# A change to a kernel

A Trainium2 kernel in Tile. Each change is traced through the code before it is run; then its result is given, and at the end why.

## The inputs

The reference program's inputs, by name, type and shape:

~~~text
x: float32 [16, 256, 256]
ctx_1024: float32 [16, 120, 256]
L0_attn_W_KQV: float32 [768, 256]
L0_attn_W_O: float32 [256, 256]
L0_xattn_Wq: float32 [256, 256]
L0_xattn_bq: float32 [256]
L0_xattn_Wk: float32 [256, 256]
L0_xattn_bk: float32 [256]
L0_xattn_Wv: float32 [256, 256]
L0_xattn_bv: float32 [256]
L0_xattn_Wo: float32 [256, 256]
L0_xattn_bo: float32 [256]
L0_ffn_Wq: float32 [256, 512]
L0_ffn_bq: float32 [512]
L0_ffn_K1: float32 [64, 32]
L0_ffn_K2: float32 [64, 32]
L0_ffn_W_up: float32 [16384, 256]
L0_ffn_W_down: float32 [16384, 256]
L1_attn_ocr_context: float32 [4, 512, 256]
L1_attn_Wq: float32 [256, 256]
L1_attn_bq: float32 [256]
L1_attn_Wk: float32 [256, 256]
L1_attn_bk: float32 [256]
L1_attn_Wv: float32 [256, 256]
L1_attn_bv: float32 [256]
L1_attn_Wo: float32 [256, 256]
L1_attn_bo: float32 [256]
L1_attn_ocr_bias: float32 [256]
L1_xattn_w_cq: float32 [256]
L1_xattn_b_cq: float32 []
L1_xattn_w_c: float32 [256]
L1_xattn_b_c: float32 []
L1_xattn_w_q: float32 [256]
L1_xattn_b_q: float32 []
L1_xattn_W_l: float32 [256, 1024]
L1_xattn_b_l: float32 [256]
L1_ffn_W1: float32 [8, 256, 1024]
L1_ffn_b1: float32 [8, 1024]
L1_ffn_W2: float32 [8, 1024, 256]
L1_ffn_b2: float32 [8, 256]
L1_ffn_Wr: float32 [256, 8]
L1_ffn_br: float32 [8]
~~~

## The kernel

This version passes the check below. Parts that the changes do not touch are left out, as marked.

~~~python
import math
from contextlib import ExitStack
from collections import deque
from itertools import zip_longest
import concourse.bass as bass
import concourse.tile as tile
from concourse import mybir
from concourse._compat import with_exitstack
from concourse.masks import make_identity
F32 = mybir.dt.float32
U32 = mybir.dt.uint32
AF = mybir.ActivationFunctionType
ALU = mybir.AluOpType
AX = mybir.AxisListType
PSUM = bass.MemoryType.PSUM
P = 128
D = 256
S = 256
NH = 16
DH = 16
HG, HR = 4, 32
NQ = 120
EPS = 1e-5
NEG = -1.0e30
LOWEST = -3.0e38
PH, PK, PT = 8, 64, 10
PS = 13
HS = PH * PS
NHI, NLO = 128, 32
NE, FF = 8, 1024
R_W, R_FIRST, R_TOKEN, RW = 256, 258, 259, 260
WX = 2 * FF + FF // P + FF // P * D
C_XBQ, C_XBK, C_PBQ, C_ABQ, C_OCR, C_ABK, C_XBV, C_ABV, C_WCQ, C_WC, C_WQ = 0, 4, 8, 12, 16, 20, 24, 26, 28, 30, 32
N_COLV = C_WQ + 2
R_XBO, R_ABO, R_BL, R_BR, R_SC = 0, 256, 512, 768, 776
N_ROWV = R_SC + 3
@with_exitstack
def tile_decoder(ctx: ExitStack, tc: tile.TileContext, a: dict, out: bass.AP, last: int = 6):
    nc = tc.nc
    B = a["x"].shape[0]
    NT = 2 * B
    CAP = B * S
    serial = [0]
    def T(pool, shape, tag, dt=F32, bufs=None):
        serial[0] += 1
        return pool.tile(shape, dt, tag=tag, name=f"{tag}_{serial[0]}", bufs=bufs)
    def pool(stack, name, bufs=1, space=None):
        kw = {} if space is None else {"space": space}
        return stack.enter_context(tc.tile_pool(name=name, bufs=bufs, **kw))
    cst = pool(ctx, "cst")
    xt = []
    for b in range(B):
        t = T(cst, [P, 2, D], f"x{b}")
        nc.sync.dma_start(t, a["x"][b].rearrange("(t p) d -> p t d", p=P))
        xt.append(t)
    ident = T(cst, [P, P], "ident")
    make_identity(nc, ident)
    colv = T(cst, [P, N_COLV], "colv")
    nc.scalar.dma_start(colv, a["colv"])
    rowv = T(cst, [1, N_ROWV - R_BR], "rowv")
    nc.scalar.dma_start(rowv, a["rowv"][:, R_BR:N_ROWV])
    ones = T(cst, [1, P], "ones")
    nc.vector.memset(ones, 1.0)
    eps = T(cst, [P, 1], "eps")
    nc.vector.memset(eps, EPS)
    mv = T(cst, [P, NT, 2], "mv")
    rstd = T(cst, [P, NT], "rstd")
    def col(c, n=1):
        return colv[:, c : c + n]
    def row(c, n):
        return rowv[:, c - R_BR : c - R_BR + n]
    def long_row(pool_, c):
        t = T(pool_, [1, D], "long_row")
        nc.scalar.dma_start(t, a["rowv"][:, c : c + D])
        return t
    def moments(wk, b):
        for t in range(2):
            st = T(wk, [P, 6], "bnst")
            nc.vector.bn_stats(st, xt[b][:, t, :])
            nc.vector.bn_aggr(mv[:, 2 * b + t, :], st)
    def normalized(wk, b, bufs=None):
        xn = T(wk, [P, 2, D], "xn", bufs=bufs)
        for t in range(2):
            i = 2 * b + t
            nc.vector.tensor_scalar(
                xn[:, t, :], xt[b][:, t, :], mv[:, i, 0:1], rstd[:, i : i + 1], ALU.subtract, ALU.mult
            )
        return xn
    def fresh(wk, b, group=4, bufs=None, known=False):
        if b % group == 0:
            ts = range(2 * b, 2 * (b + group))
            if not known:
                for k in range(b, b + group):
                    moments(wk, k)
            std = T(wk, [P, 2 * group], f"std{group}")
            nc.scalar.activation(std, mv[:, ts.start : ts.stop, 1], AF.Sqrt, bias=eps)
            nc.vector.reciprocal(rstd[:, ts.start : ts.stop], std)
        return normalized(wk, b, bufs)
    def transposed(ps, xn, dst):
        pt = T(ps, [P, 2, 2, P], "t1")
        for dc in range(2):
            for t in range(2):
                nc.tensor.transpose(pt[:, dc, t, :], xn[:, t, dc * P : (dc + 1) * P], ident)
        nc.scalar.copy(dst, pt.rearrange("p c t n -> p c (t n)"))
    def project(o, w, c0, n, rhs, stop=True):
        for dc in range(2):
            nc.tensor.matmul(o, lhsT=w[:, dc, c0 : c0 + n], rhs=rhs[:, dc, :], start=dc == 0, stop=stop and dc == 1)
    def project_rows(o, xT, tok, w, c0, n, bias=None):
        nr = o.shape[0]
        if bias is not None:
            nc.tensor.matmul(o, lhsT=ones[:, 0:nr], rhs=bias, start=True, stop=False)
        for dc in range(2):
            nc.tensor.matmul(
                o, lhsT=xT[:, dc, tok], rhs=w[:, dc, c0 : c0 + n], start=bias is None and dc == 0, stop=dc == 1
            )
    def run(stages, n, gap, joint=(2, 3), side=None):
        with tc.manual_schedule(engines={mybir.EngineType.PE}):
            for v in range(n + len(stages) - 1):
                going = {i: stage(v - i) for i, stage in enumerate(stages) if 0 <= v - i < n}
                pairs = [going.pop(i) for i in joint if i in going]
                others = deque(going.values())
                def others_go(k):
                    while k and others:
                        g = others.popleft()
                        if next(g, 0) is None:
                            others.append(g)
                            k -= 1
                others_go(2)
                held = []
                for g in pairs:
                    step = next(g)
                    while step is None:
                        others_go(1)
                        step = next(g)
                    held.append(step)
                while held:
                    others_go(gap(v))
                    for pair in zip_longest(*(mms for mms, _ in held)):
                        for mm in pair:
                            if mm is not None:
                                mm()
                    for _, after in held:
                        after()
                    if side is not None and v >= side[0]:
                        next(side[1], None)
                    held = [step for step in (next(g, None) for g in pairs) if step is not None]
                others_go(-1)
    class Attention:
        abufs = 4
        def __init__(self, pools, prepare, ready, kts, causal=None, band=None, qbias=None, w=None, badd=None, then=None):
            self.wk, self.ps, self.psa, self.psb = pools
            self.prepare_, self.ready_, self.kts, self.causal, self.band = prepare, ready, kts, causal, band
            self.qbias, self.w, self.badd, self.then = qbias, w, badd, then
            self.c = {}
        def stages(self):
            return [self.prepare, self.ready, self.maxima, self.weigh, self.values, self.finish]
        def prepare(self, b):
            c = self.c[b] = {}
            yield from self.prepare_(b, c)
            nc.gpsimd.memset(c["q"][:, :, :, DH : DH + 1], 0.0)
            if self.badd is not None:
                nc.gpsimd.tensor_tensor(xt[b], xt[b], self.badd.unsqueeze(1).to_broadcast([P, 2, D]), ALU.add)
        def ready(self, b):
            c = self.c[b]
            yield from self.ready_(b, c)
            if "kT" not in c:
                c["kT"] = T(self.wk, [P, HG, S], "kT", bufs=3)
                yield from self.turned(c["kT"], c["k"])
            c["qT"] = T(self.wk, [P, HG, S], "qT", bufs=2)
            yield from self.turned(c["qT"], c["q"], self.qbias)
        def turned(self, dst, src, bias=None):
            for gp in range(0, HG, 2):
                pt = T(self.ps, [P, 2, 2, P], "t1")
                for g in range(2):
                    for t in range(2):
                        h = HG * (gp + g)
                        nc.tensor.transpose(
                            pt[:, g, t, :], src[:, t, h : h + HG, :].rearrange("p h r -> p (h r)"), ident
                        )
                pf = pt.rearrange("p g t n -> p g (t n)")
                if bias is None:
                    nc.scalar.copy(dst[:, gp : gp + 2, :], pf)
                else:
                    for g in range(2):
                        nc.scalar.activation(
                            dst[:, gp + g, :], pf[:, g, :], AF.Identity, bias=bias[:, gp + g : gp + g + 1]
                        )
                yield
        def scores(self, sc, lhs, ls, rhs, rs, g0, ng, rp):
            def one(r, g):
                rows_ = slice(HR * (rp + r), HR * (rp + r + 1))
                nc.tensor.matmul(
                    sc[0 : ls.stop - ls.start, r, g, 0 : rs.stop - rs.start],
                    lhsT=lhs[rows_, g0 + g, ls],
                    rhs=rhs[rows_, g0 + g, rs],
                    start=True,
                    stop=True,
                )
            return [lambda r=r, g=g: one(r, g) for g in range(ng) for r in range(2)]
        def maxima(self, b):
            c, wk = self.c[b], self.wk
            qT = c["qT"]
            for qt in range(2):
                qs = slice(qt * P, (qt + 1) * P)
                nk = sum(kn for k0, kn, q0 in self.kts if q0 < (qt + 1) * P)
                ng = 4 if nk <= P else 2
                for g0 in range(0, HG, ng):
                    for rp in (0, 2):
                        sc = T(self.psa, [P, 2, ng, 512 // ng], "sa")
                        mms = self.scores(sc, qT, qs, c["kT"], slice(0, nk), g0, ng, rp)
                        to = c["q"][:, qt, HG * g0 : HG * (g0 + ng), DH].rearrange("p (g r) -> p r g", r=HG)
                        to = to[:, rp : rp + 2, :]
                        def after(sc=sc, to=to, nk=nk, ng=ng):
                            if self.causal is None:
                                nc.vector.tensor_reduce(to, sc[:, :, :, 0:nk], AX.X, ALU.max)
                                return
                            own = T(wk, [P, 2, ng, P], "own", bufs=1)
                            for r in range(2):
                                nc.vector.tensor_tensor(
                                    own[:, r],
                                    sc[:, r, :, nk - P : nk],
                                    self.causal.unsqueeze(1).to_broadcast([P, ng, P]),
                                    ALU.add,
                                )
                            if nk == P:
                                nc.vector.tensor_reduce(to, own, AX.X, ALU.max)
                                return
                            m = T(wk, [P, 2, 2, ng], "m2")
                            nc.vector.tensor_reduce(m[:, 0], sc[:, :, :, 0 : nk - P], AX.X, ALU.max)
                            nc.vector.tensor_reduce(m[:, 1], own, AX.X, ALU.max)
                            nc.vector.tensor_tensor(to, m[:, 0], m[:, 1], ALU.max)
                        yield mms, after
        def weigh(self, b):
            c, wk = self.c[b], self.wk
            qmT = T(wk, [P, HG, S], "qmT")
            yield from self.turned(qmT, c["q"], self.qbias)
            c["pT"] = {}
            per = max(512 // (S - q0) for k0, kn, q0 in self.kts)
            for gp in range(0, HG, per):
                for kt in reversed(range(len(self.kts))):
                    k0, kn, q0 = self.kts[kt]
                    nq = S - q0
                    ng = 512 // nq
                    for g0 in range(gp, gp + per, ng):
                        for rp in (2, 0):
                            sc = T(self.psb, [P, 2, ng, nq], "sb")
                            mms = self.scores(sc, c["kT"], slice(k0, k0 + kn), qmT, slice(q0, S), g0, ng, rp)
                            pT = T(wk, [P, 2, ng, nq], "pT", bufs=self.pbufs)
                            for g in range(ng):
                                c["pT"][kt, g0 + g, rp] = pT, g
                            def after(sc=sc, pT=pT, kt=kt, kn=kn, ng=ng):
                                nc.scalar.activation(pT[0:kn], sc[0:kn], AF.Exp, scale=1.0 / math.sqrt(DH))
                                if self.causal is not None:
                                    own = pT[:, :, :, 0:P]
                                    nc.gpsimd.affine_select(
                                        own, own, pattern=[[0, 2], [0, ng], [1, P]], compare_op=ALU.is_ge, fill=0.0,
                                        base=0, channel_multiplier=-1,
                                    )
                                if self.band is not None:
                                    q1, n = self.band[kt]
                                    for r in range(2):
                                        own = pT[:, r, :, q1 : q1 + n]
                                        nc.gpsimd.tensor_tensor(
                                            own, own, self.bandf[:, kt, 0:n].unsqueeze(1).to_broadcast([P, ng, n]),
                                            ALU.mult,
                                        )
                            yield mms, after
        def values(self, b):
            c, wk, ps = self.c[b], self.wk, self.ps
            oS = T(wk, [P, HG, S], "oS", bufs=1)
            for g0 in range(0, HG, 2):
                oT = T(ps, [P, 2, S], "t2")
                for g in range(2):
                    for qt in range(2):
                        kts = [kt for kt in range(len(self.kts)) if self.kts[kt][2] <= qt * P]
                        for kt in kts:
                            k0, kn, q0 = self.kts[kt]
                            for r in range(HG):
                                pT, i = c["pT"][kt, g0 + g, r // 2 * 2]
                                nc.tensor.matmul(
                                    oT[HR * r : HR * (r + 1), g, qt * P : (qt + 1) * P],
                                    lhsT=c["v"][0:kn, kt, HG * (g0 + g) + r, :],
                                    rhs=pT[0:kn, r % 2, i, qt * P - q0 : (qt + 1) * P - q0],
                                    start=kt == kts[0],
                                    stop=kt == kts[-1],
                                )
                    yield
                nc.scalar.copy(oS[:, g0 : g0 + 2, :], oT)
                yield
            for t in range(2):
                ts = slice(t * P, (t + 1) * P)
                o = T(ps, [P, NH, HR], "t2")
                for g in range(HG):
                    nc.tensor.transpose(
                        o[:, HG * g : HG * (g + 1), :].rearrange("p h r -> p (h r)"), oS[:, g, ts], ident
                    )
                rs = T(wk, [P, NH], "rs")
                nc.vector.reciprocal(rs, o[:, :, DH])
                ao = T(wk, [P, NH, DH], "ao", bufs=self.abufs)
                nc.vector.tensor_tensor(ao, o[:, :, 0:DH], rs.unsqueeze(2).to_broadcast([P, NH, DH]), ALU.mult)
                c["ao", t] = ao
                yield
        def finish(self, b):
            c, wk, ps = self.c[b], self.wk, self.ps
            for t in range(2):
                aof = c["ao", t].rearrange("p h d -> p (h d)")
                pt = T(ps, [P, 2, P], "t2")
                for k in range(2):
                    nc.tensor.transpose(pt[:, k, :], aof[:, k * P : (k + 1) * P], ident)
                aoT = T(wk, [P, 2, P], "aoT")
                nc.scalar.copy(aoT, pt)
                c["aoT", t] = aoT
                yield
            for t in range(2):
                y = T(ps, [P, D], "t2")
                project_rows(y, c["aoT", t], slice(0, P), self.w, 0, D)
                nc.vector.tensor_add(xt[b][:, t, :], xt[b][:, t, :], y)
                yield
            if self.then is not None:
                self.then(b)
            del self.c[b]
    def ringed(pool_, shape, tag, n, value):
        ring = []
        for i in range(n):
            t = T(pool_, shape, f"{tag}{i}")
            nc.gpsimd.memset(t, value)
            ring.append(t)
        return ring
    def folded(st_pool, ps, w, bv, bo):
        bvb = T(st_pool, [P, 2, P], "bvb")
        nc.vector.tensor_copy(bvb, col(bv, 2).unsqueeze(2).to_broadcast([P, 2, P]))
        pb = T(ps, [P, D], "t1")
        for c in range(2):
            nc.tensor.matmul(pb, lhsT=bvb[:, c, :], rhs=w[:, c, :], start=c == 0, stop=False)
        nc.tensor.matmul(pb, lhsT=ones, rhs=long_row(st_pool, bo), start=False, stop=True)
        r = T(st_pool, [P, D], "brow")
        nc.vector.tensor_copy(r, pb)
        return r
    def done():
        for b in range(B):
            nc.sync.dma_start(out[b * S : (b + 1) * S, :].rearrange("(t p) d -> p t d", p=P), xt[b])
    rows = T(pool(ctx, "dr", 1, bass.MemoryType.DRAM), [NE * CAP, RW], "rows")
    EARLY = 3
# ... lines 344 to 350 left out
    shift = T(w0, [P, NT], "shift")
    for u in range(EARLY):
        units[u] = {"unit": u, "xnT": T(w0, [P, 2, P], f"xnT{u}")}
    found = [(T(w0, [P, 2 * PH, 16], f"v{i}"), T(w0, [P, 2 * PH, 16], f"vi{i}", U32)) for i in range(EARLY)]
    def scaling(us):
        nc.scalar.activation(rstd[:, us], mv[:, us, 1], AF.Sqrt, bias=eps)
        nc.vector.reciprocal(rstd[:, us], rstd[:, us])
        nc.vector.scalar_tensor_tensor(shift[:, us], mv[:, us, 0], -1.0, rstd[:, us], ALU.mult, ALU.mult)
    def front(u, res, wk, ps, psb, qtag=("qT",)):
        b, t = divmod(u, 2)
        xn = T(wk, [P, D], "xn", bufs=1)
# ... lines 362 to 369 left out
        yield
        pq = T(*psb(4, P))
        for c in range(4):
            project(pq[:, c, :], wq, c * P, P, xnT)
# ... lines 374 to 376 left out
        yield
        sc = res["sc"] = res.get("sc") or T(wk, [P, 2 * PH, PK], "sc", bufs=2)
        for c in range(0, 4, 2):
            pS = T(*psb(2, 2 * P))
            for k in range(2):
                nc.tensor.matmul(pS[:, k, :], lhsT=qT[:, c + k, :], rhs=keys12, start=True, stop=True)
            nc.scalar.copy(sc[:, 4 * c : 4 * c + 8, :].rearrange("p (c n) k -> p c (n k)", c=2), pS)
            yield
    def lists(res, wk, finer=False):
        sc = res["sc"]
        v, vi = res["v"], res["vi"] = found[res["unit"] % len(found)]
        for g0 in range(0, 2 * PH, 2):
            gs = (g0, g0 + 1)
            scratch = [T(wk, [P, PK], "scratch", bufs=2 if finer else 4) for _ in gs]
            for g in gs:
                nc.vector.max(out=v[:, g, 0:8], in_=sc[:, g, :])
            for g in gs:
                nc.vector.max_index(out=vi[:, g, 0:8], in_max=v[:, g, 0:8], in_values=sc[:, g, :])
            for g in gs:
                nc.vector.match_replace(
                    out=scratch[g - g0], in_to_replace=v[:, g, 0:8], in_values=sc[:, g, :], imm_value=LOWEST
                )
            if finer:
# ... lines 400 to 405 left out
    with ExitStack() as st:
# ... lines 407 to 427 left out
        AHEAD = 8
        items = [(0, b) for b in range(AHEAD)]
        for b in range(B):
            items.append((1, b))
            if b + AHEAD < B:
                items.append((0, b + AHEAD))
        place = {item: n for n, item in enumerate(items)}
        def self_prepare(b, c):
            xnT = T(wk, [P, 2, S], "xnT", bufs=1)
            transposed(ps, fresh(wk, b, bufs=1), xnT)
            yield
            k, q, v = c["k"], c["q"], c["v"] = ks[b % 2], qs[place[0, b] % 4], vs[place[0, b] % 5]
            for t in range(2):
                ts = slice(t * P, (t + 1) * P)
                pp = T(ps, [P, 2 * NH, 2, half], "t1")
                project_rows(pp.rearrange("p h s d -> p (h s d)"), xnT, ts, wa, 0, 2 * D)
                ra = T(wk, [P, 2 * NH, 2, half], "ra", bufs=1)
                rb = T(wk, [P, 2 * NH, 2, half], "rb", bufs=1)
                nc.vector.tensor_tensor(
                    ra.rearrange("p h s d -> p (h s) d"),
                    pp.rearrange("p h s d -> p (h s) d"),
                    rope[:, t, 0:1, :].to_broadcast([P, 4 * NH, half]),
                    ALU.mult,
                )
                for s in range(2):
                    nc.vector.tensor_tensor(
                        rb[:, :, s, :],
                        pp[:, :, 1 - s, :],
                        rope[:, t, 1 + s : 2 + s, :].to_broadcast([P, 2 * NH, half]),
                        ALU.mult,
                    )
                for i, to in enumerate((k, q)):
                    hs = slice(i * NH, (i + 1) * NH)
                    nc.gpsimd.tensor_tensor(
                        to[:, t, :, 0:DH],
                        ra[:, hs].rearrange("p h s d -> p h (s d)"),
                        rb[:, hs].rearrange("p h s d -> p h (s d)"),
                        ALU.add,
                    )
                yield
            pv = T(ps, [P, 2, D], "t1")
            for t in range(2):
                project_rows(pv[:, t, :], xnT, slice(t * P, (t + 1) * P), wa, 2 * D, D)
            nc.scalar.copy(v[:, :, :, 0:DH], pv.rearrange("p t (h d) -> p t h d", h=NH))
            yield
        def nothing(b, c):
            yield from ()
        def cross_prepare(b, c):
            cT = T(wk, [P, 2, NQ], "cT")
            nc.sync.dma_start(cT, a["ctxT"][b].rearrange("(c p) q -> p c q", p=P))
            xnT = T(wk, [P, 2, S], "xnT", bufs=1)
            transposed(ps, fresh(wk, b, 2, bufs=1, known=True), xnT)
            yield
            q, v = c["q"], c["v"] = qs[place[1, b] % 4], vs[place[1, b] % 5]
            pq = T(ps, [P, 2, D], "t1")
            for t in range(2):
                project_rows(pq[:, t, :], xnT, slice(t * P, (t + 1) * P), wx, 0, D)
            nc.scalar.copy(q[:, :, :, 0:DH], pq.rearrange("p t (h d) -> p t h d", h=NH))
            c["cT"] = cT
            yield
        def cross_ready(b, c):
            cT, v = c["cT"], c["v"]
            pk = T(ps, [P, HG, P], "t1")
            c["kT"] = T(wk, [P, HG, S], "kT", bufs=3)
            for g in range(HG):
                project(pk[:, g, 0:NQ], wx, D + g * P, P, cT)
            for g in range(HG):
                nc.scalar.activation(c["kT"][:, g, 0:NQ], pk[:, g, 0:NQ], AF.Identity, bias=col(C_XBK + g))
            yield
            pv = T(ps, [P, D], "t1")
            project_rows(pv[0:NQ], cT, slice(0, NQ), wx, 3 * D, D)
            nc.scalar.copy(v[0:NQ, 0, :, 0:DH], pv[0:NQ].rearrange("p (h d) -> p h d", h=NH))
            yield
        def first_units():
            yield
            for b in range((EARLY + 1) // 2):
                scaling(slice(2 * b, min(2 * b + 2, EARLY)))
            yield
            for u in range(EARLY):
                units[u]["sc"] = T(wk, [P, 2 * PH, PK], "sc", bufs=1)
                yield from front(u, units[u], wk, ps, lambda *shape: (ps, [P, *shape], "t1"), ("pqT", F32, 1))
                yield from lists(units[u], wk, True)
        wxo = wx[:, :, 4 * D : 5 * D]
        layers = [
            Attention(pools, self_prepare, nothing, [(0, P, 0), (P, P, P)], causal=causal, w=wo,
                then=lambda b: moments(wk, b),
            ),
            Attention(
                pools, cross_prepare, cross_ready, [(0, NQ, 0)], qbias=col(C_XBQ, HG), w=wxo,
                badd=folded(w1, ps, wxo, C_XBV, R_XBO), then=lambda b: moments(wk, b),
            ),
        ]
        for layer in layers:
            layer.pbufs, layer.abufs = 9, 3
        def both(i):
            return lambda n: layers[items[n][0]].stages()[i](items[n][1])
        def gap(v):
            return 3 if all(items[n][0] for n in (v - 2, v - 3) if 0 <= n < 2 * B) else 2
        run([both(i) for i in range(6)], 2 * B, gap, side=(place[1, (EARLY - 1) // 2] + 7, first_units()))
    if last == 2:
        return done()
    with ExitStack() as st:
        w3 = pool(st, "w3")
        w_dn = T(w3, [P, 2, NLO, NHI], "w_dn")
        w_up = T(w3, [P, NLO, D], "w_up")
        for dc in range(2):
            nc.sync.dma_start(w_dn[:, dc], a["p_dn"][dc * P : (dc + 1) * P])
        nc.sync.dma_start(w_up, a["p_up"])
        iota = T(w3, [P, PK], "iota")
        nc.gpsimd.iota(iota, pattern=[[1, PK]], base=0, channel_multiplier=0, allow_small_or_imprecise_dtypes=True)
        wk = pool(st, "wk3", 1)
        ps = pool(st, "ps3", 2, PSUM)
        ps2 = pool(st, "acc3", 1, PSUM)
        psb = pool(st, "big3", 1, PSUM)
        ps3 = pool(st, "wij3", 2, PSUM)
        NC = 16
        L = 4
        STEPS = NLO // L
        NA, NB = 2 * PT, (PT - 2) * 3
        def big(*shape):
            return psb, [P, *shape], "big"
        def choice(res):
            v, vi = res["v"], res["vi"]
            ix = T(wk, [P, 2 * PH, PT], "ix")
            nc.scalar.copy(ix, vi[:, :, 0:PT])
            v4 = v.rearrange("p (h s) k -> p h s k", s=2)
            ix4 = ix.rearrange("p (h s) k -> p h s k", s=2)
            def halves(u):
                return (
                    u[:, :, 0:NA].rearrange("p h (i j) -> p h i j", j=PT),
                    u[:, :, NA : NA + NB].rearrange("p h (i j) -> p h i j", j=3),
                )
            parts = ((0, 2, PT), (2, PT, 3))
            sums = T(wk, [P, PH, NA + NB], "sums")
            for o, (i0, i1, nj) in zip(halves(sums), parts):
                nc.vector.tensor_tensor(
                    o,
                    v4[:, :, 0, i0:i1].unsqueeze(3).to_broadcast([P, PH, i1 - i0, nj]),
                    v4[:, :, 1, 0:nj].unsqueeze(2).to_broadcast([P, PH, i1 - i0, nj]),
                    ALU.add,
                )
            bv = T(wk, [P, PH, 16], "bv")
            left = T(wk, [P, PH, NA + NB], "left")
            for hs in (range(0, 2), range(2, 5), range(5, PH)):
                for h in hs:
                    nc.vector.max(out=bv[:, h, 0:8], in_=sums[:, h, :])
                for h in hs:
                    nc.vector.match_replace(
                        out=left[:, h, :], in_to_replace=bv[:, h, 0:8], in_values=sums[:, h, :], imm_value=LOWEST
                    )
                for h in hs:
                    nc.vector.max(out=bv[:, h, 8:16], in_=left[:, h, :])
                if hs[-1] < PH - 1:
                    yield
            nc.vector.memset(bv[:, :, PT:16], LOWEST)
            ex = T(wk, [P, PH, NA + NB], "ex")
            nc.gpsimd.tensor_tensor(ex, sums, bv[:, :, 0:1].to_broadcast([P, PH, NA + NB]), ALU.subtract)
            nc.scalar.activation(ex, ex, AF.Exp)
            yield
            rest = T(wk, [P, PH, NA + NB], "rest")
            for h in range(PH):
                nc.vector.match_replace(
                    out=rest[:, h, :], in_to_replace=bv[:, h, 8:16], in_values=left[:, h, :], imm_value=LOWEST
                )
            on = rest
            nc.vector.tensor_scalar(on, rest, LOWEST, None, ALU.is_equal)
            yield
            X = T(wk, [P, 3, PH, NA + NB], "X")
            nc.vector.tensor_tensor(X[:, 0], on, ex, ALU.mult)
            for k in range(2):
                for o, m, (i0, i1, nj) in zip(halves(X[:, 1 + k]), halves(on), parts):
                    w = ix4[:, :, 0, i0:i1].unsqueeze(3) if k == 0 else ix4[:, :, 1, 0:nj].unsqueeze(2)
                    nc.vector.tensor_tensor(o, m, w.to_broadcast([P, PH, i1 - i0, nj]), ALU.mult)
            yield
            Xf = X.rearrange("p k h c -> p (k h) c")
            slots = T(wk, [P, 3, PH, PS], "slots", bufs=2)
            Sf = slots.rearrange("p k h s -> p (k h) s")
            def at(i, j):
                return i * PT + j if i < 2 else NA + (i - 2) * 3 + j
            def cells(i, j, n=1):
                return Xf[:, :, at(i, j) : at(i, j) + n]
            nc.scalar.copy(Sf[:, :, 0:1], cells(0, 0))
            nc.gpsimd.tensor_tensor(
                Sf[:, :, 1:9], cells(0, 1, 8), Xf[:, :, at(2, 0) : at(9, 0) + 1 : 3][:, :, ::-1], ALU.add
# ... lines 612 to 626 left out
        def turned(slots):
            wij = T(ps3, [HS, 3, P], "wij")
            for i in range(3):
                nc.tensor.transpose(wij[:, i, :], slots[:, i].rearrange("p h s -> p (h s)"), ident)
            w = T(wk, [HS, P], "w", bufs=2)
            nc.scalar.copy(w, wij[:, 0, :])
            return wij, w
        def places(turned, c):
# ... lines 635 to 637 left out
            for k in (1, 2):
# ... lines 639 to 644 left out
                )
                hot.append(t)
            nc.gpsimd.tensor_tensor(
                hot[1], hot[1], w[:, cs].unsqueeze(2).to_broadcast([HS, NC, PK]), ALU.mult
            )
            return hot
        def spread(gate, hot, c):
            hi, hj = hot
            pg = T(ps, [NHI, NC, NLO], "t1")
            for t in range(NC):
                for q in range(4):
                    i0, j0 = (q // 2) * NLO, (q % 2) * NLO
                    nc.tensor.matmul(
                        pg[q * NLO : (q + 1) * NLO, t, :],
                        lhsT=hi[:, t, i0 : i0 + NLO],
                        rhs=hj[:, t, j0 : j0 + NLO],
                        start=True,
                        stop=True,
                    )
            nc.scalar.copy(gate[:, :, c * NC : (c + 1) * NC].rearrange("p l t -> p t l"), pg)
        LAG = 2
        def dense(acc, xnT, gate, s, held):
            if s < STEPS:
                ph = T(ps, [NHI, L, P], "hid")
# ... lines 669 to 672 left out
                nc.gpsimd.tensor_tensor(hg, hg, gate[:, s * L : (s + 1) * L, :], ALU.mult)
                held.append(hg)
            if s >= LAG:
                hg = held.pop(0)
                for i in range(L):
                    l = (s - LAG) * L + i
                    nc.tensor.matmul(acc, lhsT=hg[:, i, :], rhs=w_up[:, l, :], start=l == 0, stop=l == NLO - 1)
        nc.sync.dma_start(out[CAP : CAP + P, :], a["zeros"][0:P, 0:D])
        for r in range(0, NE * CAP, 8 * P):
            nc.sync.dma_start(rows[r : r + 8 * P, :], a["zeros"])
        scaling(slice(EARLY, NT))
        hot = done_ = acc = None
        with tc.manual_schedule(engines={mybir.EngineType.PE, mybir.EngineType.DVE}):
            for v in range(EARLY - 2, NT + 3):
                for k in (v + 1, v):
                    if 0 <= k < NT:
                        units.setdefault(k, {"unit": k})
                listing = lists(units[v], wk) if EARLY <= v < NT else iter(())
                choosing = choice(units[v - 1]) if 0 <= v - 1 < NT else iter(())
                fronting = front(v + 1, units[v + 1], wk, ps, big) if EARLY <= v + 1 < NT else iter(())
                spreading, summing = units.get(v - 2), units.get(v - 3)
                if spreading is not None:
                    spreading["gate"] = T(wk, [NHI, NLO, P], "gate", bufs=2)
                if summing is not None:
                    held = []
                for s in range(STEPS):
                    if s == LAG and summing is not None:
                        acc = T(ps2, [P, D], "acc")
                    if summing is not None:
                        dense(acc, summing["xnT"], summing["gate"], s, held)
                    if s == STEPS - 1 and 0 <= v - 1 < NT:
                        units[v - 1]["turned"] = turned(units[v - 1]["slots"])
                    if s in (2, 3, 4, 5):
                        next(fronting, None)
                    now = hot
                    if s < STEPS - 1 and spreading is not None:
                        hot = places(spreading["turned"], s + 1)
                    elif s == STEPS - 1 and 0 <= v - 1 < NT:
                        hot = places(units[v - 1]["turned"], 0)
                    if spreading is not None:
                        spread(spreading["gate"], now, s)
                    next(choosing, None)
                    next(listing, None)
                    if s == 0 and done_ is not None:
                        b, t = divmod(v - 4, 2)
                        nc.vector.tensor_add(xt[b][:, t, :], xt[b][:, t, :], done_)
                if summing is not None:
                    for s in range(STEPS, STEPS + LAG):
                        dense(acc, summing["xnT"], summing["gate"], s, held)
                    done_ = acc
                    del units[v - 3]
# ... lines 724 to 727 left out
    with ExitStack() as st:
# ... lines 729 to 731 left out
        NBD = P + 2
# ... lines 733 to 758 left out
        def band_ready(b, c):
            xnT = c["xnT"]
            c["kT"] = T(wk, [P, HG, S], "kT", bufs=3)
            for g0 in range(0, HG, 2):
                pk = T(ps, [P, 2, S], "t1")
                for g in range(2):
                    project(pk[:, g, :], wa, D + (g0 + g) * P, P, xnT)
                for g in range(2):
                    nc.scalar.activation(c["kT"][:, g0 + g, :], pk[:, g, :], AF.Identity, bias=col(C_ABK + g0 + g))
                yield
# ... lines 769 to 773 left out
        layer.bandf, layer.pbufs = bandf, 14
        run(layer.stages(), B, lambda v: 2)
    if last == 4:
        return done()
    TS = 2 * P
    NTL = 2 * CAP // TS + NE - 1
    with ExitStack() as st:
# ... lines 781 to 790 left out
        ps = pool(s6, "ps5", 2, PSUM)
        def iota(shape, tag, step, base=0, by_row=0):
            t = T(w6, [P, shape], tag)
            nc.gpsimd.iota(
                t, pattern=[[step, shape]], base=base, channel_multiplier=by_row, allow_small_or_imprecise_dtypes=True
            )
            return t
# ... lines 798 to 802 left out
        tiles = iota(NTL, "tiles", 1)
# ... lines 804 to 810 left out
        pb = T(ps, [P, D], "t1")
        nc.tensor.matmul(pb, lhsT=ones, rhs=long_row(w4, R_BL), start=True, stop=True)
        badd = T(w4, [P, D], "badd")
        nc.vector.tensor_copy(badd, pb)
        free = [T(w6, [P, 2, NE], "free0")]
        nc.vector.tensor_copy(free[0][:, 0], regions)
        AHEAD = 3
        context = {}
        def load(b):
            cx = T(wk, [NQ, D], "cx", bufs=9)
            nc.sync.dma_start(cx, a["ctx"][b])
            cT = T(wk, [P, 2, NQ], "cT", bufs=5)
            nc.sync.dma_start(cT, a["ctxT"][b].rearrange("(c p) q -> p c q", p=P))
            context[b] = cx, cT
# ... lines 825 to 837 left out
        def flow(b):
# ... lines 839 to 858 left out
            for t in range(2):
                project_rows(p_s[:, t], xnT, slice(t * P, (t + 1) * P), qc, 0, NQ, qrow)
            nc.vector.tensor_reduce(nm, p_s, AX.X, ALU.max, negate=True)
            for t in range(2):
                nc.scalar.activation(
# ... lines 864 to 870 left out
            for t in range(2):
                nc.tensor.matmul(pm[:, t, :], lhsT=nm[:, t : t + 1], rhs=ident, start=True, stop=True)
            low = T(wk, [1, 1], "low")
            nc.vector.tensor_reduce(low, pm, AX.XY, ALU.min)
# ... lines 875 to 886 left out
            for t in range(2):
                nc.tensor.matmul(pb[:, t : t + 1], lhsT=be[:, t, :], rhs=bz, start=True, stop=True)
            batt = T(wk, [P, 2], "batt")
            nc.scalar.copy(batt, pb)
            yield
            pc = T(ps, [P, 2, S], "t2")
            for dc in range(2):
                nc.tensor.matmul(
                    pc[:, dc, :],
                    lhsT=cx[:, dc * P : (dc + 1) * P],
                    rhs=aT.rearrange("p t n -> p (t n)"),
                    start=True,
                    stop=True,
                )
            att = T(wk, [P, 2, S], "att")
            nc.scalar.copy(att, pc)
            both = T(wk, [P, 2, S], "both")
            nc.vector.tensor_tensor(both, xnT, pc, ALU.mult)
            yield
            pd = T(ps, [P, 2], "row")
# ... lines 907 to 924 left out
            for t in range(2):
                parts = [(u, w, c) for u, w in ((att, wl[:, 2:4]), (both, wl[:, 4:6]), (xnT, wb)) for c in range(2)]
                for i, (u, w, c) in enumerate(parts):
                    nc.tensor.matmul(
# ... lines 929 to 959 left out
            def over(u):
                return u.unsqueeze(2).to_broadcast([P, 2, NE])
# ... lines 962 to 978 left out
            def by_choice(u):
                return u.unsqueeze(1).to_broadcast([P, 2, 2, NE])
# ... lines 981 to 994 left out
            for i, w in enumerate((before_me, all_ones)):
                nc.tensor.matmul(pr[:, i], lhsT=w, rhs=either, start=True, stop=True)
            now = free.pop()
            then = T(w6, [P, 2, NE], f"free{(b + 1) % 2}")
            free.append(then)
            nc.vector.tensor_add(now[:, 1], now[:, 0], pr[:, 1, 0])
            nc.vector.tensor_add(then[:, 0], now[:, 1], pr[:, 1, 1])
            place = T(wk, [P, 2, NE], "place")
            nc.vector.tensor_add(place, now, pr[:, 0])
            got = T(wk, [P, 2, 2, 2, NE], "got")
            for i, u in enumerate((place, rw)):
                for k in range(2):
                    nc.vector.tensor_tensor(got[:, i, k], pick[:, k], u, ALU.mult)
# ... lines 1008 to 1015 left out
            nc.gpsimd.iota(
                xr[:, :, R_TOKEN], pattern=[[P, 2]], base=b * S, channel_multiplier=1,
                allow_small_or_imprecise_dtypes=True,
            )
            for t in range(2):
                for k in range(2):
# ... lines 1022 to 1026 left out
                    )
                    tc.declare_no_dep(ins.ins, group="rows", reason="no two tokens have one place")
                    tc.add_to_no_dep_group("rows", ins.ins)
            yield
# ... lines 1031 to 1037 left out
            for t in range(2):
                nc.tensor.matmul(y[:, t], lhsT=rT[:, t, :], rhs=b2, start=True, stop=True)
            nc.vector.tensor_add(xt[b], xt[b], y)
            nc.sync.dma_start(out[b * S : (b + 1) * S, :].rearrange("(t p) d -> p t d", p=P), xt[b])
        with tc.manual_schedule(engines={mybir.EngineType.PE}):
            going, turn = [], 0
            while going or turn < 2 * B:
                if turn % 2 == 0 and turn < 2 * B:
                    going.append(flow(turn // 2))
                going = [g for g in going if next(g, 0) is None]
                turn += 1
        if last == 5:
# ... lines 1050 to 1073 left out
        def by_tile(u):
            return u.unsqueeze(1).to_broadcast([P, NTL, NE])
        def of_tile(u, n=NE):
            return u.unsqueeze(2).to_broadcast([P, NTL, n])
# ... lines 1078 to 1106 left out
        def experts_tile(j):
# ... lines 1108 to 1115 left out
            for h in range(2):
# ... lines 1117 to 1141 left out
                nc.vector.tensor_add(toi, to, spare)
                ids.append(toi)
                share.append(sh)
            xT = T(wk, [P, 2, TS], "xT")
            nc.scalar.copy(xT, pt.rearrange("p c t n -> p c (t n)"))
# ... lines 1147 to 1170 left out
        OPEN = (NE - 1) // 2
# ... lines 1172 to 1176 left out
def arrays_of(np, v):
    f = np.float32
    def cols(u):
        return np.asarray(u).reshape(-1, P).T
    def rows(*us):
        return np.concatenate([np.asarray(u).reshape(1, -1) for u in us], axis=1)
# ... lines 1183 to 1186 left out
    def by_rows(u, behind=0.0):
        u = np.asarray(u)
        r = np.zeros((*u.shape[:-1], NH, HR), f)
        r[..., 0:DH] = u.reshape(*u.shape[:-1], NH, DH)
        r[..., DH] = behind
        return r.reshape(*u.shape[:-1], NH * HR)
    def qkvo(layer):
        w = [np.asarray(v[f"{layer}_W{n}"]).T for n in "qkvo"]
        return np.concatenate([w[0], by_rows(w[1]), w[2], w[3]], axis=1)
# ... lines 1196 to 1259 left out
    }
    return {n: np.ascontiguousarray(u) for n, u in arrays.items()}
def kernel(**inputs):
    import numpy as np
    import concourse.bacc as bacc
    from concourse.bass_utils import run_bass_kernel_spmd
    arrays = arrays_of(np, inputs)
    nc = bacc.Bacc("TRN2", target_bir_lowering=False, num_devices=1)
    aps = {
        n: nc.dram_tensor(f"in_{n}", u.shape, mybir.dt.from_np(u.dtype), kind="ExternalInput").ap()
        for n, u in arrays.items()
    }
    shape = arrays["x"].shape
    n = shape[0] * shape[1]
    out = nc.dram_tensor("out_y", (n + P, D), F32, kind="ExternalOutput").ap()
    with tile.TileContext(nc) as tc:
        tile_decoder(tc, aps, out)
    r = run_bass_kernel_spmd(nc, [{f"in_{n}": u for n, u in arrays.items()}], core_ids=[0])
    return r.results[0]["out_y"][:n].reshape(shape)
~~~

## The check

Each version is built for the chip and then run in the instruction-level simulator with its race detector on. The run must end, and the outputs must be finite and agree with the reference within bounds. A version can fail by a data race, a semaphore race, a deadlock, NaN or inf, wrong values, a read of memory that it has not written, or a refusal by the build. The simulator fills memory that was never written with NaN and refuses most reads of bytes that still belong to an earlier tile. Tile gives a tile its slot at its first write; tiles of one tag take their slots in the order in which the code first writes them, while other ready work may be reordered; a deadlock over slots is found when the kernel is built.

## Change 1, to the kernel above

~~~diff
--- before.py
+++ after.py
@@ -113,12 +113,14 @@
             nc.tensor.matmul(
                 o, lhsT=xT[:, dc, tok], rhs=w[:, dc, c0 : c0 + n], start=bias is None and dc == 0, stop=dc == 1
             )
-    def run(stages, n, gap, joint=(2, 3), side=None):
+    def run(stages, n, gap, joint=(2, 3), side=None, alone=None):
         with tc.manual_schedule(engines={mybir.EngineType.PE}):
             for v in range(n + len(stages) - 1):
                 going = {i: stage(v - i) for i, stage in enumerate(stages) if 0 <= v - i < n}
                 pairs = [going.pop(i) for i in joint if i in going]
                 others = deque(going.values())
+                if alone is not None:
+                    alone[0] = False
                 def others_go(k):
                     while k and others:
                         g = others.popleft()
@@ -143,10 +145,16 @@
                         after()
                     if side is not None and v >= side[0]:
                         next(side[1], None)
-                    held = [step for step in (next(g, None) for g in pairs) if step is not None]
+                    following = [(g, next(g, None)) for g in pairs]
+                    pairs = [g for g, step in following if step is not None]
+                    held = [step for g, step in following if step is not None]
+                    if alone is not None and len(held) == 1:
+                        alone[0] = True
+                        held += [step for step in (next(pairs[0], None),) if step is not None]
                 others_go(-1)
     class Attention:
         abufs = 4
+        alone = [False]
         def __init__(self, pools, prepare, ready, kts, causal=None, band=None, qbias=None, w=None, badd=None, then=None):
             self.wk, self.ps, self.psa, self.psb = pools
             self.prepare_, self.ready_, self.kts, self.causal, self.band = prepare, ready, kts, causal, band
@@ -206,7 +214,7 @@
                 ng = 4 if nk <= P else 2
                 for g0 in range(0, HG, ng):
                     for rp in (0, 2):
-                        sc = T(self.psa, [P, 2, ng, 512 // ng], "sa")
+                        sc = T(self.psa, [P, 2, ng, 512 // ng], "sb" if self.alone[0] and rp else "sa")
                         mms = self.scores(sc, qT, qs, c["kT"], slice(0, nk), g0, ng, rp)
                         to = c["q"][:, qt, HG * g0 : HG * (g0 + ng), DH].rearrange("p (g r) -> p r g", r=HG)
                         to = to[:, rp : rp + 2, :]
@@ -243,7 +251,7 @@
                     ng = 512 // nq
                     for g0 in range(gp, gp + per, ng):
                         for rp in (2, 0):
-                            sc = T(self.psb, [P, 2, ng, nq], "sb")
+                            sc = T(self.psb, [P, 2, ng, nq], "sa" if self.alone[0] and not rp else "sb")
                             mms = self.scores(sc, c["kT"], slice(k0, k0 + kn), qmT, slice(q0, S), g0, ng, rp)
                             pT = T(wk, [P, 2, ng, nq], "pT", bufs=self.pbufs)
                             for g in range(ng):
@@ -522,8 +530,11 @@
         def both(i):
             return lambda n: layers[items[n][0]].stages()[i](items[n][1])
         def gap(v):
-            return 3 if all(items[n][0] for n in (v - 2, v - 3) if 0 <= n < 2 * B) else 2
-        run([both(i) for i in range(6)], 2 * B, gap, side=(place[1, (EARLY - 1) // 2] + 7, first_units()))
+            return 2 if not any(items[n][0] for n in (v - 2, v - 3) if 0 <= n < 2 * B) else 3
+        run(
+            [both(i) for i in range(6)], 2 * B, gap, side=(place[1, (EARLY - 1) // 2] + 7, first_units()),
+            alone=layers[0].alone,
+        )
     if last == 2:
         return done()
     with ExitStack() as st:
~~~

### Trace

1. The diff, hunk by hunk.
 - `run` gets `alone=None`, and each turn `v` sets `alone[0] = False`.
 - After each joint step, `following` and `pairs` drop finished generators. With one held step left, `alone[0] = True` and a second step of the same generator is appended to `held`.
 - `Attention` gets a class list `alone = [False]`.
 - `maxima`: the score tile from `self.psa` takes tag "sb" if alone and `rp` is 2, else "sa".
 - `weigh`: the score tile from `self.psb` takes tag "sa" if alone and `rp` is 0, else "sb".
 - `gap(v)` returns 3 if any of items v-2, v-3 is cross attention (before: only if all are). The first `run` call passes `alone=layers[0].alone`.
 No shape changes. No explicit semaphore is touched.

2. Tile sizes in PSUM. "sa" is `[P, 2, ng, 512 // ng]` in F32: 2 * 512 * 4 = 4096 bytes, two banks. "sb" is `[P, 2, ng, nq]` with `ng = 512 // nq`: again 4096 bytes, two banks. "t1" is `[P, 2, 2, P]`, 2048 bytes, one bank. "t2" is `[P, 2, S]`, 2048 bytes, one bank. The Trainium skill (PSUM — Partial Sum Buffer) gives 8 banks of 2 KiB per partition.

3. Who owns the slots? The line that builds `pools` is left out. The tags narrow it down. `self.ps` serves "t1" and "t2", at least two banks, so at most six remain for the scores.
 - If `psa` and `psb` are one pool, that pool holds both tags at one `bufs`, as neither call passes its own `bufs`. Two bufs would cost 2 * 2 * 2 = 8 banks, leaving nothing for "t1" and "t2". So "sa" and "sb" have one slot each.
 - If they are two pools, the new tags "sb" in `psa` and "sa" in `psb` are additional slots. Even at one buf each, four tags * 2 banks = 8, plus at least 2 for `ps` = 10, above 8.
 The change switches the tag and leaves the pool name alone, which shares slots only when both names are one pool. Both cases are kept open.

4. Number of score steps. Self `maxima`: qt 0 has nk = 128, ng = 4, giving rp 0, 2. qt 1 has nk = 256, ng = 2, g0 0 and 2, giving rp 0, 2, 0, 2. Six steps. Self `weigh`: kt 1 gives rp 2, 0 and kt 0 gives rp 2, 0, 2, 0, six steps. Cross `maxima`: two qt with rp 0, 2, four steps. Cross `weigh`: ng = 2, gp 0 and 2, rp 2, 0 each, four steps.

5. Middle turn with self and cross mixed: does the doubling find different tags? The shorter generator ends after four joint steps. For self `maxima`, step 4 (rp 0) is made with `alone[0]` False, tag "sa". The flag becomes True and step 5 (rp 2) takes "sb". For self `weigh`, step 4 (rp 2) is "sb" and step 5 (rp 0) takes "sa". Two slots for two tiles, and the other generator's tiles were finished by their `after()`. This case closes in the one-pool reading.

6. First score turn, v = 2. `going` holds stages 0, 1 and 2, since v-3 is negative. So `pairs` is `[maxima(0)]` and `held` starts with step 0 (qt 0, rp 0), tag "sa", flag False. Its matmuls and `after()` go out.
 - `following` calls `next` on the generator with the flag still False. Step 1 (qt 0, rp 2) runs `T(self.psa, ..., "sb" if self.alone[0] and rp else "sa")` and gets "sa".
 - `len(held) == 1`, so `alone[0] = True`, and step 2 (qt 1, g0 0, rp 0) is drawn. `self.alone[0] and rp` is 0, hence "sa" again.
 `held` is now two steps, both tagged "sa". With one "sa" slot, do their writes need both tiles at once?

7. The issue order is `for pair in zip_longest(*(mms for mms, _ in held)): for mm in pair: ... mm()`. Step 1 has 4 * 2 = 8 matmuls, step 2 has 2 * 2 = 4. PE order is step 1 mm 0, step 2 mm 0, step 1 mm 1, and so on. `tc.manual_schedule(engines={mybir.EngineType.PE})` keeps that order. Step 1 mm 0 is the first write of its tile and takes the only slot. Step 2 mm 0 is the first write of the next "sa" tile and needs that slot released. The release depends on every accessor of step 1's tile: its matmuls 1 to 7, behind step 2 mm 0 on the PE, and the vector `tensor_tensor` calls in `after`, which wait for those matmuls. Nothing can advance. The reorder window of the tensor engine concerns only weight loads in the Trainium skill (TensorE: Matmul & The Clock Gate), so it offers no way past. This is a cycle over slots, found when the kernel is built, independent of data.

8. Remaining steps of v = 2, were it passed: steps 3 (rp 2) and 4 (rp 0) are drawn with the flag True and get "sb" and "sa". Step 5 (rp 2) gets "sb" alone. Only the first doubled pair is out of phase.

9. Last score turn, v = 2B + 2: only `weigh` of item 2B-1, a cross item, is left. Step 0 (rp 2) is "sb". Step 1 (rp 0) is drawn with the flag False: "sb". Step 2 (rp 2) is drawn with it True: "sb". The same cycle appears on the "sb" slot.

10. Does the flag leak? `run` clears it only at the start of a turn when `alone` is passed, and the last turn leaves it True. The later `run(layer.stages(), B, lambda v: 2)` passes none, so the later layer reads True throughout: rp 2 in `maxima` is "sb", rp 0 in `weigh` is "sa". Joint steps pair maxima rp 0 with weigh rp 2, then rp 2 with rp 0, so tags in each pair differ if one pool backs both. That layer's pool line is left out. This adds risk but comes after step 6.

11. Other points. `next(pairs[0], None)` may return None and the comprehension filters it. Finished generators leaving `pairs` change nothing, since `next(g, None)` on them gave None before. The closures bind `sc`, `to`, `pT`, `kt`, `ng` as defaults, and `scores` returns lambdas over its own call frame, so two steps of one generator do not mix operands. `own` has `bufs=1` but is written and read wholly inside one `after()`, and the two `after()` calls run in sequence. The larger `gap` only advances the other stages sooner. Operands and engines are unchanged.

12. Weighing. In the one-pool reading the first doubled pair at v = 2 asks for two live tiles from one "sa" slot, with interleaved in-order PE writes: a certain deadlock at build. In the two-pool reading the new tags need at least 10 of 8 banks, a refusal for space. Neither reading passes. The tag-only switch points to the shared pool, so the forecast is the slot deadlock, with the space refusal as the alternative.

Verdict before the run: it deadlocks (chance of passing: 5 in 100).

### Result

The version deadlocked.

~~~text
DeadlockException: Deadlock detected!
Tile cT_668_3014 (needed by I-3015, InstDMACopy from kernel.py::485) is waiting for a slot of tag 'cT' of pool 'wk1' (bufs=2); all of that tag's slots are held by cT_428_1860, cT_561_2482.
Tile xn_181_681 (needed by I-682, InstTensorScalarPtr from kernel.py::85) is waiting for a slot of tag 'xn' of pool 'wk1' (bufs=1); all of that tag's slots are held by xn_125_448.
Tile sa_104_357 (needed by I-376, InstMatmult from kernel.py::200) is waiting for a slot of tag 'sa' of pool 'sc1' (bufs=1); all of that tag's slots are held by sa_103_356.
If the tiles on a line above must be live at the same time, raise bufs= for their tag or give some of them another tag.
  line 1286, in kernel: with tile.TileContext(nc) as tc:
~~~

## Trying a fix

Step 6 of the trace found this fault. The `sa_104` line shows it: `sa_103` holds the only "sa" slot of `sc1`. The repair pairs a lone generator's first two steps, which also mends step 9, and clears the flag after each turn, which ends step 10's leak.

~~~diff
--- before.py
+++ after.py
@@ -120,6 +120,4 @@
                 pairs = [going.pop(i) for i in joint if i in going]
                 others = deque(going.values())
-                if alone is not None:
-                    alone[0] = False
                 def others_go(k):
                     while k and others:
@@ -136,4 +134,7 @@
                         step = next(g)
                     held.append(step)
+                if alone is not None and len(held) == 1:
+                    alone[0] = True
+                    held += [step for step in (next(pairs[0], None),) if step is not None]
                 while held:
                     others_go(gap(v))
@@ -153,4 +154,6 @@
                         held += [step for step in (next(pairs[0], None),) if step is not None]
                 others_go(-1)
+                if alone is not None:
+                    alone[0] = False
     class Attention:
         abufs = 4
~~~

At v = 2 the pairs become 0 with 1, 2 with 3 and 4 with 5, each "sa" with "sb". The last turn pairs "sb" with "sa". Mixed turns keep step 5's phase. The nine pT slots still suffice, since values releases old tiles before a PE write depends on them. The remaining risks are that the side generator gets fewer calls, and that left-out lines may count on the old number. Both look small. Chance of passing: 88 in 100.

The patched version passed the check.

The run confirms that pairing a lone generator's first two steps cures the fault and that the nine pT slots suffice; the patched version was not run on a chip. It gives up no part of the change, but the side generator gets fewer calls.

"which ends step 10's leak" is false: the two turns after the last scores already reset the flag. Moving the reset mends nothing, and no run tested it alone.

## Why change 1 failed

The deciding rule comes from the message and the code: two tiles whose matmuls interleave in a fixed PE order are live together and need two slots. The original kernel was protected by holding at most one `maxima` and one `weigh` step, always on different tags.

On a chip. The build stops while the instructions are being ordered, so no program exists and nothing reaches a chip.

The trace in hindsight. The forecast was right. Steps 6 and 7 decided it: steps 1 and 2 both "sa", 8 and 4 matmuls interleaved; the counts hold.

Step 10 is false: "the last turn leaves it True". Turns run to v = 2B + 4; the last turn with scores is v = 2B + 2, and the two after it reset the flag to False with `pairs` empty. The later layer thus reads False, not "True throughout", and keeps its old tags.

Step 3 left the pools open because their line is left out. The message's `sc1` with `bufs=1`, and a refusal for slots and not for space, bear out the one-pool reading.

Step 9's second cycle, at v = 2B + 2 on "sb", follows from the code but was not reached. The patched version lacks it: it pairs "sb" with "sa" there.

To carry over. When a change holds two steps of one generator at once and picks their tags by a flag read while the tile is created, list for each kind of turn, the first and last included, the flag's value at each draw, and check that two tiles whose matmuls interleave in a fixed PE order never share a one-slot tag.
